# Final per-set aggregation on the tensor engine: transposes and late count products widened from 125 to 128 stationary columns

A Trainium2 kernel in raw Bass, reviewed for correctness before it was run.

## The reference

~~~python
import numpy as np
import jax
import jax.numpy as jnp
def _softmax(x, axis=-1):
    return jax.nn.softmax(x, axis=axis)
def _gelu(x):
    return jax.nn.gelu(x, approximate=True)
def _silu(x):
    return jax.nn.silu(x)
def _sigmoid(x):
    return jax.nn.sigmoid(x)
def _layernorm(x, axis=-1, eps=1e-05):
    m = jnp.mean(x, axis=axis, keepdims=True)
    v = jnp.var(x, axis=axis, keepdims=True)
    return (x - m) / jnp.sqrt(v + eps)
def _scatter_add(tgt, idx, src, axis=0):
    return tgt.at[idx].add(src)
def _segment_sum(src, seg, n):
    return jax.ops.segment_sum(src, seg, n)
kernel_name = 'mk_gnn_resnorm_d2_gnn_r8_2f79fb'
def setup_inputs(seed: int=0):
    np.random.seed(seed)
    _w = jnp.asarray
    def _rec_inputs():
        import jax
        import jax.numpy as jnp
        _gk = jax.random.key(seed)
        x = -0.0001006 + 1 * jax.random.normal(jax.random.fold_in(_gk, 1), (6250, 96), jnp.float32)
        _s = jax.random.randint(jax.random.fold_in(_gk, 2), (50000,), 0, 6250, jnp.int32)
        _d = jax.random.randint(jax.random.fold_in(_gk, 3), (50000,), 0, 6250, jnp.int32)
        _loop = jnp.arange(6250, dtype=jnp.int32)
        src = jnp.concatenate([_s, _d, _loop])
        dst = jnp.concatenate([_d, _s, _loop])
        _o = jnp.argsort(dst, stable=True)
        src = src[_o]
        dst = dst[_o]
        edge_attr_96 = -4.21973e-06 + 0.0999841 * jax.random.normal(jax.random.fold_in(_gk, 12), (106250, 96), jnp.float32)
        return (x, src, dst, edge_attr_96)
    x, src, dst, edge_attr_96 = _rec_inputs()
    def _L0_gnn_setup():
        import jax, jax.numpy as jnp
        import numpy as np
        N_NODES = 6250
        N_EDGES = 100000
        HID = 96
        def _gelu(x):
            return jax.nn.gelu(x, approximate=False)
        key = jax.random.key(seed)
        ks = jax.random.split(key, 12)
        s = 1.0 / np.sqrt(HID)
        return {'x_feat': jax.random.normal(ks[0], (N_NODES, HID), jnp.float32), 'bases': jax.random.normal(ks[1], (N_EDGES, HID), jnp.float32) * 0.1, 'W_pre': jax.random.normal(ks[2], (HID, HID), jnp.float32) * s, 'b_pre': jax.random.normal(ks[3], (HID,), jnp.float32) * s, 'W1': jax.random.normal(ks[4], (HID, HID), jnp.float32) * s, 'b1': jax.random.normal(ks[5], (HID,), jnp.float32) * s, 'W2': jax.random.normal(ks[6], (HID, HID), jnp.float32) * s, 'b2': jax.random.normal(ks[7], (HID,), jnp.float32) * s, 'src': jax.random.randint(ks[8], (N_EDGES,), 0, N_NODES, jnp.int32), 'dst': jax.random.randint(ks[9], (N_EDGES,), 0, N_NODES, jnp.int32)}
    _L0_gnn_all = _L0_gnn_setup()
    _L0_gnn_in = {k: v for k, v in _L0_gnn_all.items() if k in ('W_pre', 'b_pre', 'W1', 'b1', 'W2', 'b2')}
    del _L0_gnn_all
    def _L1_gnn_setup():
        import jax, jax.numpy as jnp
        import numpy as np
        N_NODES = 6250
        N_EDGES = 100000
        D_IN = 96
        D_OUT = 96
        key = jax.random.key(seed)
        k1, k2, k3, k4, k5, k6 = jax.random.split(key, 6)
        x = jax.random.normal(k1, (N_NODES, D_IN), dtype=jnp.float32)
        edge_index = jax.random.randint(k2, (2, N_EDGES), 0, N_NODES, dtype=jnp.int32)
        W_lin = jax.random.normal(k3, (D_OUT, D_IN), dtype=jnp.float32) * 0.1
        b_lin = jax.random.normal(k4, (D_OUT,), dtype=jnp.float32) * 0.1
        W_root = jax.random.normal(k5, (D_OUT, D_IN), dtype=jnp.float32) * 0.1
        b_root = jax.random.normal(k6, (D_OUT,), dtype=jnp.float32) * 0.1
        return {'x': x, 'edge_index': edge_index, 'W_lin': W_lin, 'b_lin': b_lin, 'W_root': W_root, 'b_root': b_root}
    _L1_gnn_all = _L1_gnn_setup()
    _L1_gnn_in = {k: v for k, v in _L1_gnn_all.items() if k in ('W_lin', 'b_lin', 'W_root', 'b_root')}
    del _L1_gnn_all
    return {'x': x, 'src': src, 'dst': dst, 'edge_attr_96': edge_attr_96, 'L0_gnn_W_pre': _L0_gnn_in['W_pre'], 'L0_gnn_b_pre': _L0_gnn_in['b_pre'], 'L0_gnn_W1': _L0_gnn_in['W1'], 'L0_gnn_b1': _L0_gnn_in['b1'], 'L0_gnn_W2': _L0_gnn_in['W2'], 'L0_gnn_b2': _L0_gnn_in['b2'], 'L1_gnn_W_lin': _L1_gnn_in['W_lin'], 'L1_gnn_b_lin': _L1_gnn_in['b_lin'], 'L1_gnn_W_root': _L1_gnn_in['W_root'], 'L1_gnn_b_root': _L1_gnn_in['b_root']}
def reference(x, src, dst, edge_attr_96, L0_gnn_W_pre, L0_gnn_b_pre, L0_gnn_W1, L0_gnn_b1, L0_gnn_W2, L0_gnn_b2, L1_gnn_W_lin, L1_gnn_b_lin, L1_gnn_W_root, L1_gnn_b_root):
    import jax
    import jax.numpy as jnp
    def _L0_gnn_ref(x_feat, bases, W_pre, b_pre, W1, b1, W2, b2, src, dst):
        import jax, jax.numpy as jnp
        import numpy as np
        N_NODES = 6250
        N_EDGES = 100000
        HID = 96
        def _gelu(x):
            return jax.nn.gelu(x, approximate=False)
        n = x_feat.shape[0]
        h = _gelu(x_feat @ W_pre + b_pre)
        msg = h[src] * bases
        aggr = jax.ops.segment_sum(msg, dst, num_segments=n)
        x = x_feat + aggr
        y = _gelu(_gelu(x @ W1 + b1) @ W2 + b2)
        return x + y
    def _L1_gnn_ref(x, edge_index, W_lin, b_lin, W_root, b_root):
        import jax, jax.numpy as jnp
        import numpy as np
        N_NODES = 6250
        N_EDGES = 100000
        D_IN = 96
        D_OUT = 96
        src, dst = (edge_index[0], edge_index[1])
        n = x.shape[0]
        deg = jax.ops.segment_sum(jnp.ones(src.shape[0], dtype=x.dtype), dst, num_segments=n)
        dinv = jax.lax.rsqrt(jnp.maximum(deg, 1.0))
        norm = dinv[src] * dinv[dst]
        h = x @ W_lin.T + b_lin
        msgs = h[src] * norm[:, None]
        agg = jax.ops.segment_sum(msgs, dst, num_segments=n)
        out = agg + x @ W_root.T + b_root
        return jax.nn.relu(out)
    edge_index = jnp.stack([src, dst])
    x = _layernorm(x + _L0_gnn_ref(x, edge_attr_96, L0_gnn_W_pre, L0_gnn_b_pre, L0_gnn_W1, L0_gnn_b1, L0_gnn_W2, L0_gnn_b2, src, dst), axis=-1)
    x = _layernorm(x + _L1_gnn_ref(x, edge_index, L1_gnn_W_lin, L1_gnn_b_lin, L1_gnn_W_root, L1_gnn_b_root), axis=-1)
    return x
_drawn_inputs = setup_inputs
def setup_inputs(seed=0):
    import zlib
    import numpy as np
    out = dict(_drawn_inputs(seed))
    spreads = {}
    factors = {'L0_gnn_b_pre': 3.805}
    for name, (base, spread) in spreads.items():
        noise = np.random.default_rng([zlib.crc32(name.encode()), seed]).standard_normal(out[name].shape)
        drawn = base * np.exp(spread * noise) if base else spread * noise
        out[name] = jnp.asarray(drawn.astype(out[name].dtype))
    for name, factor in factors.items():
        out[name] = (out[name] * factor).astype(out[name].dtype)
    return out
~~~

## The kernel before

This version passed the check below.

Parts that the change does not touch are left out, as marked.

~~~python
from contextlib import ExitStack
import concourse.bass as bass
from concourse import mybir
F32 = mybir.dt.float32
BF16 = mybir.dt.bfloat16
I32 = mybir.dt.int32
ALU = mybir.AluOpType
ACT = mybir.ActivationFunctionType
AX = mybir.AxisListType
P = 128
N_NODES, D = 6250, 96
N_EDGES = 106250
EPS = 1e-5
UT = 5
GU = 3
BODY_TILES = N_EDGES // P
REM = N_EDGES - BODY_TILES * P
UNITS = BODY_TILES // UT
TAILS = [P] * (BODY_TILES - UNITS * UT) + [REM]
ALL_UNITS = UNITS + 1
COLS = BODY_TILES + 1
WIDE = 52
GROUPS = WIDE + UNITS - WIDE * GU
GT = GU * UT
WIDE_COLS = WIDE * GT
LAST_COL = (UNITS - 1) * UT
WIN = 128
NARROW = 64
WINDOWS = -(-N_NODES // WIN)
GS, ES, MS = 8, 4, 5
EARLY = 8
EARLY_TILES = EARLY * UT
CT = 4
CN = CT * P
NT = -(-N_NODES // P)
NP = NT * P
REST = N_NODES - (NT - 1) * P
WHOLE = tuple(range(0, NT, CT)) + (NT,)
FINE = (0,) + tuple(range(3, NT - 5, CT)) + (NT - 4, NT - 2, NT)
CHUNKS = len(WHOLE) - 1
CUTS = len(FINE) - 1
BATCHES = -(-EARLY_TILES // CT)
XT_AT = (0, 1, 4, 8, CHUNKS)
PHASES = (16, 8)
RATE, RATE_LAST = 1.25, (1.5, 2, 3, 3, 5, 8)
TWO_FROM = 8
LATER = 1
ZS = 5
BY_VECTOR = 2
WD = 5
NW = N_NODES // WD
PAIRS = NW // 2
PK = -(-PAIRS // P)
WK = 2 * PK
KC = NT * WD
BP = 4
BUILDS = -(-PAIRS // BP)
GW = 25
GD = GW * WD
STORES = N_NODES // GD
DN = 2 * GD
SPANS = N_NODES // DN
PS = 8
SPLIT = 12
UPPER = N_NODES - SPLIT * DN
META_AT = 7
BUILD_AT = 9
BUILD_STEP = 0.65
CREDIT = (11.0, 14.0)
LEAST = ((124, 8), (ALL_UNITS - 12, 4), (ALL_UNITS, 2))
SETS = (0, 5, 10, 15, 20, 25, 30, 35, 40, 45, 48, 50)
FINALS = len(SETS) - 1
ROWS = (slice(0, GD // 16 * 16), slice(GD // 16 * 16, GD))
EAGER = 5
EAGER_SPANS = SETS[EAGER] // 2
LOADED = (0, 1, 2, 3, 7, 4, 5, 6)
LOAD_AT, LOAD_STEP = 116, 4
# ... lines 78 to 101 left out
def span_chunk(e):
    return next(c for c in range(CUTS) if FINE[c + 1] * P >= span_end(e))
def phases_of(c):
    return [p for p in range(PHASES[0]) if c < TWO_FROM or p not in (3, 14, 15)]
def schedule():
    order, pieces, runs = [], [], []
    added = [min(last_unit(g) + LATER, ALL_UNITS) for g in range(GROUPS)]
    steps = {u: [] for u in range(ALL_UNITS)}
    at = 0
    for c in range(CUTS - 1):
        at = max(at, added[needed(c) - 1] + 1)
        rate = RATE if c < CUTS - 7 else RATE_LAST[c - (CUTS - 7)]
        phases = phases_of(c)
        for i, p in enumerate(phases):
            steps[min(at + int(i / rate), UNITS)].append((p, c))
        at = at + int((len(phases) - 1) / rate) + 1
    known, summed, apart = 0, [0] * SPANS, [None] * SPANS
    stored = [ALL_UNITS] * STORES
# ... lines 120 to 123 left out
    def begin(e):
# ... lines 125 to 127 left out
        apart[e] = len(runs) if is_apart else None
        runs.append([e, None, is_apart, takes])
        return [(e, c, len(runs) - 1, c == summed[e], c == to - 1) for c in range(summed[e], to)]
    def emit_piece(u):
        e, c, r, first, last = open_run.pop(0)
        order.append(("piece", len(pieces)))
        pieces.append((e, c, r, first, last))
        runs[r][1] = len(pieces) - 1
        summed[e] = c + 1
        if last:
            waiting.append((u, r))
    def pick(u, least):
        best, most = None, least - 1
        for e in range(SPANS):
            ready = span_chunk(e) < known or e >= SPLIT
            if ready and stored[2 * e + 1] + 4 <= u:
                gain = FINE[upto(e)] - FINE[summed[e]]
                if gain > most:
                    best, most = e, gain
        return best
    def flush(u):
        while waiting and waiting[0][0] < u:
            order.append(("dense", waiting.pop(0)[1]))
    def next_piece(u, least):
        if not open_run:
            e = pick(u, least)
            if e is not None:
                while len(waiting) > 2:
                    order.append(("dense", waiting.pop(0)[1]))
                open_run.extend(begin(e))
        if open_run:
            emit_piece(min(u, UNITS))
    for u in range(ALL_UNITS):
        order.append(("unit", u))
        if u >= ALL_UNITS - GS:
            order.append(("back", u - (ALL_UNITS - GS)))
        if u == META_AT:
            order.append(("meta", 0))
        order += [("add", g) for g in range(GROUPS) if added[g] == u]
        flush(u)
        order += [("store", k) for k in range(STORES) if stored[k] == u]
        if u >= LOAD_AT and (u - LOAD_AT) % LOAD_STEP == 0 and (u - LOAD_AT) // LOAD_STEP < len(LOADED):
            order.append(("load", LOADED[(u - LOAD_AT) // LOAD_STEP]))
        credit += CREDIT[u > built]
        pairs = []
        for j in range(BUILDS):
            if BUILD_AT + int(j * BUILD_STEP) == u:
                order.append(("build", j))
                pairs += range(j * BP, min(j * BP + BP, PAIRS))
        slots = max(len(pairs), 2 * CT)
        for i in range(slots):
            for k, (p, c) in enumerate(steps[u]):
                if k * slots // len(steps[u]) == i:
                    order.append(("step0", p, c))
                    if p == phases_of(c)[-1]:
                        known = c + 1
            if i < len(pairs):
                order.append(("pair", pairs[i]))
                for k in range(STORES):
                    if last_pair_of(k) == pairs[i]:
# ... lines 188 to 204 left out
    for p in phases_of(CUTS - 1):
        order.append(("step0", p, CUTS - 1))
        order.extend(("step1",) + step for step in behind.get(p, ()))
    done = [x[2] for x in order if x[0:2] == ("step1", 1)]
# ... lines 209 to 220 left out
def build(nc, x, xT_in, src, dst, first, tile_first, tile_rows, edge, edge_tail, W_pre, b_pre, W1, b1, W2, b2,
          WlinT, b_lin, WrootT, b_root, out):
    with ExitStack() as ctx:
        def sb(name, shape, dt=F32):
            return ctx.enter_context(nc.sbuf_tensor(name, shape, dt))
        def sem(name):
            return ctx.enter_context(nc.semaphore(name))
        def sems(name):
            return [sem(name + "_r0"), sem(name + "_r1")]
        table = [nc.dram_tensor("table_h", (NP, D), F32).ap(),
                 nc.dram_tensor("table_t", (NP, D), F32).ap()]
        x2_hbm = nc.dram_tensor("x2_hbm", (NP, D), F32).ap()
        counts_hbm = nc.dram_tensor("counts_hbm", (STORES, P, NT * GD), BF16).ap()
        early_late = sb("early_late", [P, NT * 3 * D // 2])
        xT = early_late[0:D + 1, 0:NP]
        parts = early_late[:].bitcast(BF16).rearrange("p (a q d) -> p a q d", q=3, d=D)
        counts_raw = sb("counts_raw", [P, 2 * NT * GD // 2])
        counts = counts_raw[:].bitcast(BF16).rearrange("p (s a n) -> p s a n", s=2, n=GD)
        below = counts_raw[:, 0:WK * COLS // 2].bitcast(BF16)
# ... lines 240 to 243 left out
        piece = piece_raw[:].bitcast(BF16).rearrange("p (s h n) -> p s h n", s=PS, h=2)
        hots_raw = sb("hots_raw", [P, 2 * BP * (P + KC)])
        hots = hots_raw[:].bitcast(BF16).rearrange("p (s n) -> p s n", s=2)
        def hot_b(j):
            return hots[:, j % 2, 0:BP * P * 2].rearrange("p (i b w) -> p i b w", i=BP, w=2)
        def hot_k(j):
            return hots[:, j % 2, BP * P * 2:].rearrange("p (i k w) -> p i k w", i=BP, w=2)
        def scratch(raw, q, dt=F32):
            return raw[:, q * WK * P:(q + 1) * WK * P].bitcast(dt).rearrange("p (k e) -> p k e", e=P)
        sel, step_d, step_s = (scratch(piece_raw, q) for q in range(3))
        more_d, more_s, next_d, next_s = (scratch(hots_raw, q // 2)[:, q % 2 * PK:(q % 2 + 1) * PK] for q in range(4))
        is_next = counts_raw[:, PK * 6 * P:PK * 7 * P].rearrange("p (k e) -> p k e", e=P)
        src_i, blk_i = scratch(piece_raw, 0, I32), scratch(piece_raw, 2, I32)
        src_b, src_bf = scratch(hots_raw, 0, I32), scratch(hots_raw, 1)
        valid, key = scratch(piece_raw, 0), scratch(piece_raw, 2)
        sumT = sb("sumT", [D + 1, NP + WIN])
        kb = sb("kb", [P, 2 * WK * P], BF16)
        srcs = sb("srcs", [P, COLS], I32)
        dsts = sb("dsts", [P, COLS], I32)
        base = sb("base", [P, GROUPS], I32)
        rel = sb("rel", [P, COLS])
        taken = sb("taken", [P, GROUPS])
        ident = sb("ident", [P, P])
        iota = sb("iota", [P, 256])
        thr = sb("thr", [P, WK])
        tiles_below = sb("tiles_below", [P, PK])
        widx = sb("widx", [P, PK], I32)
        win_start = sb("win_start", [P, WINDOWS])
        w_pre = sb("w_pre", [D + 1, D])
        w1 = sb("w1", [D, D])
        b1c = sb("b1c", [D, 1])
        w2 = sb("w2", [D + 1, D])
        w_lin = sb("w_lin", [D + 1, D])
        w_root = sb("w_root", [D + 1, D])
        gath = sb("gath", [P, GS * UT, D])
        edg = sb("edg", [P, ES, UT, D])
        msg = sb("msg", [P, MS, UT, D + 1])
        onehot = sb("onehot", [P, MS, UT, WIN])
        rooms = {c: room for room, sets in ((counts_raw[:], (0, 1, 2, 3, 7)), (hots_raw[:], (4, 5, 6)),
                                            (edg[:].rearrange("p s j d -> p (s j d)"), (8, 9, 10)))
                 for c in sets}
        taken_up = {}
        last_counts = []
        for c in range(FINALS):
            tiles = 2 * tiles_of_cut(CUTS - 1) if c < EAGER else tiles_of_cut(CUTS - 1)
            words = (SETS[c + 1] - SETS[c]) * tiles * GD // 2
            at = taken_up.get(id(rooms[c]), 0)
            taken_up[id(rooms[c])] = at + words
            last_counts.append(rooms[c][:, at:at + words].bitcast(BF16).rearrange("p (h n) -> p h n", n=tiles * GD))
        colsT = sb("colsT", [D + 1, CN])
        xTc = sb("xTc", [D + 1, CN])
        xc = sb("xc", [P, CT, D])
        y1 = sb("y1", [D + 1, CN])
        y2 = sb("y2", [P, CT, D])
        x2T = sb("x2T", [D + 1, CN])
        xr = sb("xr", [P, CT, D + 1])
        stage = sb("stage", [P, ZS * UT * D])
        h_out = stage[:, 0:4 * CT * D].rearrange("p (s n) -> p s n", s=4)
        z = stage[:].rearrange("p (s t d) -> p s t d", s=ZS, d=D)
        bns = sb("bns", [P, ZS, UT, 6])
        mean = sb("mean", [P, ZS, UT])
        gap = sb("gap", [P, ZS, UT])
        gap_sq = sb("gap_sq", [P, ZS, UT])
        spread = sb("spread", [P, ZS, UT])
        inv = sb("inv", [P, ZS, UT])
        shift = sb("shift", [P, ZS, UT])
        degs = sb("degs", [P, CT])
        by_degs = sb("by_degs", [P, CT])
        by_spread = sb("by_spread", [P, CT])
        eps_degs = sb("eps_degs", [P, ZS, UT])
        slot_idx = sb("slot_idx", [P, UT], I32)
        dst_f = sb("dst_f", [P, UT])
        extent = sb("extent", [P, 8])
        worst = sb("worst", [1, 4])
        flag = sb("flag", [1, 1], I32)
        def bank(name, shape):
            return ctx.enter_context(nc.psum_tensor(name, shape, F32))
        seg = [bank(f"seg{q}", [P, 512]) for q in range(2)]
        bank_a, bank_b = (bank(f"bank_{q}", [P, 512]) for q in "ab")
        bank_q = [bank(f"bank_q{q}", [P, 512]) for q in range(3)]
        counters = bank("counters", [P, 512])
        iota_ps = counters[:, 0:WIN]
        iota_b = counters[:, WIN:WIN + P].bitcast(BF16).rearrange("p (b w) -> p b w", w=2)
        iota_k = counters[:, WIN + P:WIN + P + KC].bitcast(BF16).rearrange("p (k w) -> p k w", w=2)
        s_pad = sem("s_pad")
        s_ones = sem("s_ones")
        s_init = sem("s_init")
        s_twice = sem("s_twice")
        s_identz = sem("s_identz")
        s_const = sem("s_const")
        s_zero = sem("s_zero")
        s_base = sem("s_base")
        s_xT = [sem(f"s_xT{q}") for q in range(4)]
        s_wpre = sem("s_wpre")
# ... lines 338 to 393 left out
        s_x2 = sem("s_x2")
        s_x2t = sem("s_x2t")
        s_x2T = sem("s_x2T")
        s_tmm = sem("s_tmm")
        s_rmm = sem("s_rmm")
        s_t = sem("s_t")
        s_t1 = sem("s_t1")
        s_parts = sem("s_parts")
        s_xr = sem("s_xr")
        s_shipped = sem("s_shipped")
        s_back = [sem(f"s_back{s}") for s in range(GS)]
        s_aggn = sem("s_aggn")
        s_f = sem("s_f")
        s_shift = sem("s_shift")
        s_y = sem("s_y")
        s_y_rest = sem("s_y_rest")
        s_out = [sem(f"s_out{s}") for s in range(ZS)]
        s_stat = sems("s_stat")
        s_mean = sems("s_mean")
        s_sum = sem("s_sum")
        s_mean_v = sem("s_mean_v")
        s_var = sems("s_var")
        s_sqrt = sems("s_sqrt")
        s_inv = sems("s_inv")
        order, pieces, runs, apart = schedule()
        def before(item, *of):
            return sum(1 for x in order[:order.index(item)] if x[0:len(of)] == of)
        def added_before(item):
            return before(item, "add")
        def rooted_before(item):
            return sum(1 for x in order[:order.index(item)] if x[0] == "step0" and x[1] == phases_of(x[2])[-1])
        last_pair = order.index(("pair", PAIRS - 1))
        one_bank = sum(1 for r in range(len(runs)) if any(
            x[2] == r and order.index(("piece", q)) < last_pair for q, x in enumerate(pieces)))
        def bank_of(r):
            return 2 if r < one_bank else (r - one_bank) % 3
        def sums(r):
            return bank_q[bank_of(r)]
        def run_before(r):
            return max((v for v in range(r) if bank_of(v) == bank_of(r)), default=None)
        def set_nodes(c):
            return slice(SETS[c] * GD, SETS[c + 1] * GD)
        def chunks_of(c):
            return sum(1 for f in range(CUTS) if FINE[f] * P < set_nodes(c).stop)
        def is_apart(k):
            return apart[k // 2] is not None
        def tiles_in(c, cuts=FINE):
            return cuts[c + 1] - cuts[c]
        def again_0(step):
            for c in range(CUTS):
                for p in phases_of(c):
                    step(p, CUTS + c, c)
        def again_1(step):
            for c in range(FINALS):
                for p in range(PHASES[1]):
                    step(p, FINALS + c, c)
        def out_before(n, c):
            each = 16 * len(ROWS)
            return each * (n // FINALS * len(range(c % ZS, FINALS, ZS)) + c // ZS)
        def back_count(n, c):
            return 16 * (n // FINALS * len(range(c % GS, FINALS, GS)) + c // GS + 1)
        def x_count(n):
            return 32 * (n + 1) + 16 * ((n + 1) // CUTS)
        def nodes_of(c, cuts=FINE):
            return slice(cuts[c] * P, cuts[c + 1] * P)
        def tiles_of(c, cuts=FINE):
            return slice(cuts[c], cuts[c + 1])
        def flat(a):
            return a.rearrange("p t d -> p (t d)")
        def rows_of(tab, c, cuts=FINE):
            return tab[nodes_of(c, cuts), :].rearrange("(t p) d -> p t d", p=P)
        def by_tile(bank, tiles, d=D):
            return bank[:, 0:tiles * d].rearrange("p (t d) -> p t d", d=d)
        def place_of(c):
            return (ALL_UNITS + c) % GS
        def back(c):
            return gath[0:GD, place_of(c) * UT:place_of(c) * UT + tiles_in(c, SETS)]
        def by_rows(tab, c):
            return tab[set_nodes(c), :].rearrange("(t p) d -> p t d", p=GD)
        def by_vector(c):
            return c >= FINALS - BY_VECTOR
        def of_its_kind(n, c):
            return n // FINALS * BY_VECTOR + c - (FINALS - BY_VECTOR) if by_vector(c) else \
                n // FINALS * (FINALS - BY_VECTOR) + c
        def set_bank(c):
            return (bank_q[0], bank_q[1], bank_q[2], seg[0], seg[1], bank_a, bank_b)[c % 7]
        def turned_set(c):
            return set_bank(c)[0:GD, 0:tiles_in(c, SETS) * (D + 1)].rearrange("p (t d) -> p t d", d=D + 1)
        def per_node(v, tiles):
            return v.unsqueeze(2).to_broadcast([P, tiles, D])
        def gathers_before(u):
            return sum(16 * len(sizes(v)) for v in range(EARLY, u + 1) if v % GS == u % GS)
        def edges_landed(u):
            return sum(16 * (1 if v < UNITS else len(TAILS)) for v in range(u + 1) if v % ES == u % ES)
        def batch(b):
            return range(b * CT, min((b + 1) * CT, EARLY_TILES))
# ... lines 490 to 505 left out
        def _(sp):
# ... lines 507 to 511 left out
            sp.dma_start(dsts[:, 0:COLS - 1], dst[0]).then_inc(s_dst, 16)
            sp.dma_start(base[:], first.partition_broadcast(P)).then_inc(s_dst, 16)
            sp.dma_start(dsts[0:REM, COLS - 1:COLS], dst[1]).then_inc(s_dst, 16)
            sp.dma_start(srcs[:, EARLY_TILES:COLS - 1], src[0][:, EARLY_TILES:]).then_inc(s_src, 16)
# ... lines 516 to 525 left out
            def load_x(n, c):
                if n > 0:
                    sp.wait_ge(s_zx, n)
                whole = tiles_in(c) - (c == CUTS - 1)
                sp.dma_start(xc[:, 0:whole], x[FINE[c] * P:(FINE[c] + whole) * P, :].rearrange("(t p) d -> p t d", p=P)
                             ).then_inc(s_xc, 16)
                cols = min(tiles_in(c) * P, N_NODES - FINE[c] * P)
                sp.dma_start(xTc[0:D, 0:cols], xT_in[:, FINE[c] * P:FINE[c] * P + cols]).then_inc(s_xc, 16)
                if c == CUTS - 1:
                    sp.dma_start(xc[0:REST, whole], x[N_NODES - REST:N_NODES, :]).then_inc(s_xc, 16)
# ... lines 536 to 553 left out
            def load_piece(q):
# ... lines 555 to 557 left out
                if q >= PS:
                    sp.wait_ge(s_used, q - PS + 1)
                cols = slice(FINE[c] * GD, FINE[c + 1] * GD)
                sp.dma_start(piece[:, q % PS, :, 0:tiles_in(c) * GD],
                             counts_hbm[2 * e:2 * e + 2, :, cols].rearrange("h b n -> b h n")
                             ).then_inc(s_piece[q % PS], 16)
            def load_last(c):
# ... lines 565 to 571 left out
                else:
                    sp.wait_ge(s_msg, ALL_UNITS)
                cols = slice(FINE[CUTS - 2 if c < EAGER else CUTS - 1] * GD, NT * GD)
                sp.dma_start(last_counts[c], counts_hbm[SETS[c]:SETS[c + 1], :, cols].rearrange("h b n -> b h n")
                             ).then_inc(s_load[c], 16)
            def load_back(n, c):
                sp.wait_ge(s_xr, 16 * (n // FINALS * CUTS + chunks_of(c)))
                if c >= GS:
                    sp.wait_ge(s_f, n - GS + 1)
# ... lines 581 to 649 left out
        def _(pool):
            pool.iota(iota[:], [[1, 256]], base=0, channel_multiplier=0,
                      allow_small_or_imprecise_dtypes=True)
            pool.iota(thr[:].rearrange("p (k w) -> p k w", w=2), [[2 * P * WD, PK], [WD, 2]], base=0,
                      channel_multiplier=2 * WD, allow_small_or_imprecise_dtypes=True)
            pool.memset(ident[:], 0.0).then_inc(s_identz, 1)
            pool.wait_ge(s_identz, 1)
            pool.affine_select(out=ident[:], in_=ident[:], compare_op=ALU.not_equal, fill=1.0, base=0,
# ... lines 658 to 825 left out
        def general_dve(dve, r, rows):
            if r == 0:
                dve.memset(sumT[:], 0.0).then_inc(s_cleared, 1)
                dve.wait_ge(s_cleared, 1)
                dve.wait_ge(s_const, 2)
# ... lines 831 to 867 left out
        def node_stage_0(dve, p, n, c):
# ... lines 869 to 932 left out
            if p == phases_of(c)[-1]:
                dve.wait_ge(s_rmm, n + 1)
                dve.wait_ge(s_x1, n + 1)
                if n < CUTS:
                    dve.wait_ge(s_add, added_before(("step0", p, c)))
                dve.tensor_copy(sumT[0:D, nodes_of(c)], second_bank(c)[0:D, 0:tiles * P]).then_inc(s_base, 1)
        def node_stage_1(dve, p, n, c):
            s, tiles = c % ZS, tiles_in(c, SETS)
# ... lines 941 to 983 left out
        def _(dve):
# ... lines 985 to 1011 left out
            for c in range(CUTS):
                if taken_at[c + 1] > taken_at[c]:
                    dve.memset(taken[:, taken_at[c]:taken_at[c + 1]], float(P * FINE[c]))
            dve.memset(sumT[:], 0.0).then_inc(s_zero, 1)
            dve.wait_ge(s_dst, 3 * 16)
            dve.memset(rel[:], 0.0).then_inc(s_rel, 1)
# ... lines 1018 to 1075 left out
            def add(g):
# ... lines 1077 to 1084 left out
                if rooted_before(("add", g)) > 0:
                    dve.wait_ge(s_base, rooted_before(("add", g)))
                w = reach(g)
                dve.tensor_tensor(sumT[:, bass.ds(b, w)], sumT[:, bass.ds(b, w)],
# ... lines 1089 to 1155 left out
            def dense(r):
# ... lines 1157 to 1161 left out
                else:
                    total = sumT[0:D, e * DN:e * DN + DN]
                    dve.wait_ge(s_base, span_chunk(e) + 1)
                    dve.wait_ge(s_add, added_before(("dense", r)))
                if r > 0:
                    dve.wait_ge(s_dense, r)
                if takes is not None:
                    dve.tensor_tensor(total, total, high, ALU.add).then_inc(s_taken, 1)
                    dve.wait_ge(s_taken, sum(1 for v in runs[:r + 1] if v[3] is not None))
                dve.wait_ge(s_used, q + 1)
                if is_apart and not any(v[0] == e and v[2] for v in runs[:r]):
# ... lines 1173 to 1199 left out
        def _(pe):
            pe.wait_ge(s_wpre, 32)
            def hold(semaphore, value):
                pe.wait_ge(semaphore, value)
                pe.ldweights(w_pre[:].bitcast(BF16)[:, 0:P])
            parts_known = [0]
            def hold_parts(c):
                if c + 1 > parts_known[0]:
                    hold(s_parts, c + 1)
                    parts_known[0] = c + 1
            def product(bank, left_T, w, tiles):
# ... lines 1211 to 1214 left out
            for c in range(CHUNKS):
                if c in XT_AT:
                    hold(s_xT[XT_AT.index(c)], 16)
                    hold(s_ones, XT_AT.index(c) + 1)
                if c >= 2:
                    pe.wait_ge(s_h, c - 1)
# ... lines 1221 to 1223 left out
            for b in range(BATCHES + 1):
                if b < BATCHES:
                    if b > 0:
                        hold(s_xrows_kept, b)
                    pe.wait_ge(s_xrows[b], 16 * len(batch(b)))
                    for t, tile in enumerate(batch(b)):
                        last = pe.transpose(bank_a[0:D, t * P:(t + 1) * P], gath[:, tile, :], ident[:])
                    last.then_inc(s_xrows_turned, 1)
                if b > 0:
                    c = CHUNKS + b - 1
                    if b == BATCHES:
                        hold(s_xrows_kept, b)
                    pe.wait_ge(s_h, c - 1)
                    product((bank_b, bank_q[0])[c % 2], (x2T, y1)[(b - 1) % 2], w_pre, len(batch(b - 1))
# ... lines 1238 to 1240 left out
            def unit(u):
                g = group_of(u)
                hold(s_oh, u + 1)
                if u == first_unit(g) and g >= 2:
                    hold(s_add, g - 1)
                pe.wait_ge(s_msg, u + 1)
                n = len(sizes(u))
# ... lines 1248 to 1254 left out
            def turn_windows():
                hold(s_h, CHUNKS + BATCHES)
                pe.wait_ge(s_merge, 8)
                banks = (bank_q[0], bank_q[1], bank_q[2], bank_a, bank_b)
                for i in range(2 * WK):
                    last = pe.transpose(banks[i // 4][:, i % 4 * P:(i % 4 + 1) * P],
                                        (key, src_bf)[i // WK][:, i % WK, :], ident[:])
                    if i % 4 == 3:
                        last.then_inc(s_turned, 1)
                hold(s_kb, 4)
                pe.wait_ge(s_ext, 4)
                for q, col in enumerate((3, 4, 5, 2)):
                    last = pe.transpose(bank_a[0:1, q * P:(q + 1) * P], extent[:, col:col + 1], ident[:])
                last.then_inc(s_extT, 1)
            def count_pair(m):
                j, i = m // BP, m % BP
                if i == 0:
                    hold(s_hots, j + 1)
                if m < 3:
                    pe.wait_ge(s_kb, (1, 2, 5)[m])
# ... lines 1275 to 1280 left out
            def begin_run(r):
                if run_before(r) is not None:
                    hold(s_dense, run_before(r) + 1)
                elif bank_of(r) == 2:
                    hold(s_kb, 3)
                else:
                    hold(s_kept, PAIRS)
            def sum_piece(q):
                e, c, r, first, last = pieces[q]
                if first:
                    begin_run(r)
                hold_parts(c)
                pe.wait_ge(s_piece[q % PS], 16 * (q // PS + 1))
                for i in range(tiles_in(c)):
                    rows = piece[:, q % PS, :, i * GD:(i + 1) * GD]
                    for part in range(3):
                        mm = pe.matmul(sums(r)[0:D, 0:DN], parts[:, FINE[c] + i, part, :], rows,
                                       start=(first and i == 0 and part == 0),
                                       stop=(last and i == tiles_in(c) - 1 and part == 2))
                mm.then_inc(s_used, 1)
            def step_0(p, n, c):
                tiles = tiles_in(c)
                if p == 1:
                    if n > 0:
                        hold(s_t, n)
                        hold(s_base, n)
                    else:
                        hold(s_kb, 5)
                        hold(s_flag, 1)
                    pe.wait_ge(s_x1, n + 1)
                    pe.matmul(bank_a[0:D, 0:tiles * P], w1[:], colsT[0:D, 0:tiles * P],
                              start=True, stop=True).then_inc(s_y1mm, 1)
                if p == (1 if c >= TWO_FROM else 3):
                    if c < TWO_FROM:
                        pe.wait_ge(s_y1, n + 1)
                    else:
                        pe.wait_ge(s_kept, PAIRS)
                    for t in range(tiles):
                        last = pe.transpose(second_bank(c)[:, t * (D + 1):(t + 1) * (D + 1)],
                                            colsT[:, t * P:(t + 1) * P], ident[0:D + 1, 0:D + 1])
                    last.then_inc(s_x1n, 1)
                if p == 5:
                    if c < TWO_FROM:
                        hold(s_zx, n + 1)
                    pe.wait_ge(s_y1, n + 1)
                    product(bank_a, y1, w2, tiles).then_inc(s_y2mm, 1)
                if p == 10:
                    pe.wait_ge(s_x2, n + 1)
                    for t in range(tiles):
                        last = pe.transpose(second_bank(c)[0:D + 1, t * P:(t + 1) * P], xr[:, t, :], ident[:])
                    last.then_inc(s_x2t, 1)
                if p == 12:
                    pe.wait_ge(s_x2T, n + 1)
                    product(bank_a, x2T, w_lin, tiles).then_inc(s_tmm, 1)
                if p == (12 if c >= TWO_FROM else 14):
                    if c < TWO_FROM:
                        pe.wait_ge(s_t, n + 1)
                    pe.matmul(second_bank(c)[0:D, 0:tiles * P], w_root[:], x2T[:, 0:tiles * P],
                              start=True, stop=True).then_inc(s_rmm, 1)
            def turn_set(n, c):
                if n < FINALS:
                    hold(s_dense, len(runs))
                    hold(s_add, GROUPS)
                    hold(s_base, chunks_of(c))
                else:
                    pe.wait_ge(s_ladd[1], ALL_UNITS * WINDOWS + 1)
                if c >= 7:
                    hold(s_f, n - 6)
                elif c >= 5:
                    hold(s_t, n // FINALS * CUTS + CUTS)
                    hold(s_base, n // FINALS * CUTS + CUTS)
                tiles = tiles_in(c, SETS)
                for t in range(tiles):
                    k = SETS[c] + t
                    last = pe.matmul(set_bank(c)[0:GD, t * (D + 1):(t + 1) * (D + 1)],
                                     sumT[:, k * GD:(k + 1) * GD], ident[0:D + 1, 0:D + 1], start=(t == 0),
                                     stop=(n >= FINALS and t == tiles - 1), is_transpose=True)
                    if n < FINALS and is_apart(k):
                        last = pe.matmul(set_bank(c)[0:GD, t * (D + 1):t * (D + 1) + D],
                                         upper[:, k * GD - SPLIT * DN:(k + 1) * GD - SPLIT * DN], ident[0:D, 0:D],
                                         start=False, stop=False)
                return last
            def add_counts(c, f):
                hold_parts(f)
                pe.wait_ge(s_load[c], 16)
                first = FINE[CUTS - 2 if c < EAGER else CUTS - 1]
                tiles = tiles_in(c, SETS)
                for t in reversed(range(tiles)):
                    if f < CUTS - 1 and (SETS[c] + t) // 2 >= EAGER_SPANS:
                        continue
                    for i in range(FINE[f], FINE[f + 1]):
                        for part in range(3):
                            last = pe.matmul(set_bank(c)[0:GD, t * (D + 1):t * (D + 1) + D],
                                             last_counts[c][:, t, (i - first) * GD:(i - first + 1) * GD],
                                             parts[:, i, part, :], start=False,
                                             stop=((f, t, i, part) == (CUTS - 1, 0, NT - 1, 2)))
                return last
            def step_1(p, n, c):
                if p == 0:
                    last = turn_set(n, c)
                    if n >= FINALS:
                        last.then_inc(s_aggn, 1)
                if p == 1 and n < FINALS:
                    add_counts(c, CUTS - 2)
                if p == 2 and n < FINALS:
                    add_counts(c, CUTS - 1).then_inc(s_aggn, 1)
            for item in order:
                what = item[0]
                if what == "unit":
                    unit(item[1])
                elif what == "meta":
                    turn_windows()
                elif what == "pair":
                    count_pair(item[1])
                elif what == "piece":
                    sum_piece(item[1])
                elif what == "step0":
                    step_0(item[1], item[2], item[2])
                elif what == "step1":
                    step_1(item[1], item[2], item[2])
            flag_reg = left_flag(pe)
            with pe.If_ne(flag_reg, 0):
                for r in range(2):
                    rows = (D + 1, D)[r]
                    def general_unit(g, ks, r=r, rows=rows):
                        tiles = len(ks)
                        with pe.Fori(0, WINDOWS) as w:
                            if r == 0:
                                pe.wait_ge(s_lmsg, g + 2)
                            else:
                                pe.wait_ge(s_lgath[1], g * (16 * UT) + 16 * tiles)
                            pe.wait_ge(s_loh[r], g * WINDOWS + w + 1)
                            pe.wait_ge(s_ladd[r], g * WINDOWS + w + 1)
                            for j, k in enumerate(ks):
                                values = msg[0:k, 0, j, 0:rows] if r == 0 else gath[0:k, j, 0:rows]
                                last = pe.matmul(seg[0][0:rows, 0:WIN], values, onehot[0:k, 0, j, :],
# ... lines 1417 to 1422 left out
def kernel(**inputs):
# ... lines 1424 to 1436 left out
    arrays = {
        "x": a["x"], "xT": a["x"].T,
        "src_body": src_body, "src_tail": src_tail, "dst_body": dst_body, "dst_tail": dst_tail,
        "first": a["dst"][[first_unit(g) * UT * P for g in range(GROUPS)]], "tile_first": a["dst"][::P],
        "tile_rows": np.concatenate([rows[t:COLS + t] for t in range(3) for rows in (dst_rows, src_rows)], axis=1),
        "edge": edge_body.reshape(UNITS * P, UT * D), "edge_tail": a["edge_attr_96"][UNITS * UT * P:],
# ... lines 1443 to 1450 left out
    d = {k: nc.dram_tensor(f"in_{k}", v.shape, mybir.dt.from_np(v.dtype), kind="ExternalInput").ap()
         for k, v in arrays.items()}
    out = nc.dram_tensor("out_y", (N_NODES, D), F32, kind="ExternalOutput").ap()
    build(nc, d["x"], d["xT"], (d["src_body"], d["src_tail"]), (d["dst_body"], d["dst_tail"]),
          d["first"], d["tile_first"], d["tile_rows"], d["edge"], d["edge_tail"], d["W_pre"], d["b_pre"],
          d["W1"], d["b1"], d["W2"], d["b2"],
          d["WlinT"], d["b_lin"], d["WrootT"], d["b_root"], out)
# ... lines 1458 to 1460 left out
~~~

## The change

The last stage turns each 125-node tile of `sumT` into rows and adds the late neighbour counts as bf16 products. The change gives those products a full 128-column stationary operand, so that the bf16 weight loads can take the fast path. The three extra columns come from whatever follows in memory and land in PSUM partitions 125 to 127, which no later step reads. Each loaded count set gets two words of slack behind it, the transpose is widened so the accumulation covers the same partitions, and the wait on the base sums allows for the three extra nodes.

~~~diff
--- before.py
+++ after.py
@@ -282,15 +282,16 @@
         rooms = {c: room for room, sets in ((counts_raw[:], (0, 1, 2, 3, 7)), (hots_raw[:], (4, 5, 6)),
                                             (edg[:].rearrange("p s j d -> p (s j d)"), (8, 9, 10)))
                  for c in sets}
         taken_up = {}
-        last_counts = []
+        last_counts, full_width = [], []
         for c in range(FINALS):
             tiles = 2 * tiles_of_cut(CUTS - 1) if c < EAGER else tiles_of_cut(CUTS - 1)
             words = (SETS[c + 1] - SETS[c]) * tiles * GD // 2
             at = taken_up.get(id(rooms[c]), 0)
-            taken_up[id(rooms[c])] = at + words
+            taken_up[id(rooms[c])] = at + words + 2
             last_counts.append(rooms[c][:, at:at + words].bitcast(BF16).rearrange("p (h n) -> p h n", n=tiles * GD))
+            full_width.append(rooms[c][:, at:at + words + 2].bitcast(BF16))
         colsT = sb("colsT", [D + 1, CN])
         xTc = sb("xTc", [D + 1, CN])
         xc = sb("xc", [P, CT, D])
         y1 = sb("y1", [D + 1, CN])
@@ -432,10 +433,10 @@
         def run_before(r):
             return max((v for v in range(r) if bank_of(v) == bank_of(r)), default=None)
         def set_nodes(c):
             return slice(SETS[c] * GD, SETS[c + 1] * GD)
-        def chunks_of(c):
-            return sum(1 for f in range(CUTS) if FINE[f] * P < set_nodes(c).stop)
+        def chunks_of(c, more=0):
+            return sum(1 for f in range(CUTS) if FINE[f] * P < set_nodes(c).stop + more)
         def is_apart(k):
             return apart[k // 2] is not None
         def tiles_in(c, cuts=FINE):
             return cuts[c + 1] - cuts[c]
@@ -1340,9 +1341,9 @@
             def turn_set(n, c):
                 if n < FINALS:
                     hold(s_dense, len(runs))
                     hold(s_add, GROUPS)
-                    hold(s_base, chunks_of(c))
+                    hold(s_base, chunks_of(c, P - GD))
                 else:
                     pe.wait_ge(s_ladd[1], ALL_UNITS * WINDOWS + 1)
                 if c >= 7:
                     hold(s_f, n - 6)
@@ -1351,10 +1352,10 @@
                     hold(s_base, n // FINALS * CUTS + CUTS)
                 tiles = tiles_in(c, SETS)
                 for t in range(tiles):
                     k = SETS[c] + t
-                    last = pe.matmul(set_bank(c)[0:GD, t * (D + 1):(t + 1) * (D + 1)],
-                                     sumT[:, k * GD:(k + 1) * GD], ident[0:D + 1, 0:D + 1], start=(t == 0),
+                    last = pe.matmul(set_bank(c)[:, t * (D + 1):(t + 1) * (D + 1)],
+                                     sumT[:, k * GD:k * GD + P], ident[0:D + 1, 0:D + 1], start=(t == 0),
                                      stop=(n >= FINALS and t == tiles - 1), is_transpose=True)
                     if n < FINALS and is_apart(k):
                         last = pe.matmul(set_bank(c)[0:GD, t * (D + 1):t * (D + 1) + D],
                                          upper[:, k * GD - SPLIT * DN:(k + 1) * GD - SPLIT * DN], ident[0:D, 0:D],
@@ -1368,11 +1369,12 @@
                 for t in reversed(range(tiles)):
                     if f < CUTS - 1 and (SETS[c] + t) // 2 >= EAGER_SPANS:
                         continue
                     for i in range(FINE[f], FINE[f + 1]):
+                        at = (t * (NT - first) + i - first) * GD
                         for part in range(3):
-                            last = pe.matmul(set_bank(c)[0:GD, t * (D + 1):t * (D + 1) + D],
-                                             last_counts[c][:, t, (i - first) * GD:(i - first + 1) * GD],
+                            last = pe.matmul(set_bank(c)[:, t * (D + 1):t * (D + 1) + D],
+                                             full_width[c][:, at:at + P],
                                              parts[:, i, part, :], start=False,
                                              stop=((f, t, i, part) == (CUTS - 1, 0, NT - 1, 2)))
                 return last
             def step_1(p, n, c):
~~~

## The check

The check is the build for the chip, then a run in the instruction-level simulator with its race detector on. The run must end, and the outputs must be finite and agree with the reference within bounds. The ways it can end:

A. it passes
B. a data race: two accesses to the same memory (SBUF, PSUM or DRAM) that nothing orders, a PSUM bank conflict among them
C. a semaphore race: a wait that different increments can meet, or an increment or clear that is not ordered with a wait and can change what the wait sees
D. deadlock or hang: instructions wait on each other for ever, whether the build finds the cycle, the simulator stops, or the run times out
E. NaN or inf turns up in an output or on the way
F. wrong values: finite, but they differ from the reference by more than the check allows
G. a read of memory that was never written or still holds another tile's data, or an access out of bounds
H. the build refuses the kernel: no space, an operand or instruction that the hardware rules do not allow, or a check of the builder such as low-precision accumulation
I. the chip stops the program with an error

## The review, before the run

The purpose is sound: the Trainium skill's TensorE page says fast weight load applies to 128 weights in a dtype other than fp32. What needs checking is what the three extra columns read and where they land.

**Bounds and layout, safe.** `FINE` ends 43, 45, 47, 49.
- Sets 0 to 4 hold four tiles per store, so `words` is 1250. Sets 5 to 8 hold two, so 625. Sets 9 and 10 take 375 and 250.
- With the slack, `counts_raw` uses 5635 of 6125 words, `hots_raw` 2506 of 2984, and `edg` 1256 of 1920.
- The furthest read ends at `2*words + 3` bf16 elements, and `full_width` has `2*words + 4`. No read reaches the next set.
- `at = (t * (NT - first) + i - first) * GD` matches the old `[h, tiles*GD]` layout. Odd starts existed before.
- `sumT[:, k * GD:k * GD + P]` ends at column 6253 of 6400.

**`sumT` ordering, safe.** DVE writes it; PE waits for `hold(s_dense, len(runs))`, `hold(s_add, GROUPS)` and the base count. No `FINE[f]*P` falls in the three nodes after any set end (625, 1250, …, 5000, 5625, 6000, 6250). So `chunks_of(c, P - GD)` equals the old value: no new race, no new deadlock. Pad columns 6250 to 6252 are cleared and belong to the last chunk.

**PSUM, safe.** The transpose covers 128 partitions with `start=(t == 0)`, so rows 125 to 127 are written before the `start=False` products add to them. The `upper` product stays at `0:GD`, which is legal. All four quadrants were touched already. Bank reuse keeps `hold(s_f, n - 6)`, or the `s_t` and `s_base` holds. `turned_set` reads only `0:GD`.

**Ordering of the slack words, apparently safe.** PE has passed `s_kept`, `s_hots` and `s_msg` at their final values, and `s_load[c]` follows. Earlier writers of all three rooms are therefore ordered before the read. Semaphore increments are unchanged. The shift of a few words moves no set into a new slot of `counts`, `hots` or `edg`.

**Contents of the slack words, doubtful.** `load_last` fills `last_counts[c]` only; nothing writes the slack. The last `(t, i)` of each set reads three stale bf16 values per partition.
- In `counts_raw` these are old bf16 counts, which are finite.
- In `hots_raw` they are old bf16 one-hot values, also finite.
- Sets 8, 9 and 10 live in `edg`, declared fp32 and filled with edge attributes. Their slack is at words 625–626, 1002–1003 and 1254–1255, inside edge slots 1 and 2. This memory was written, so it is no uninitialised read, but it is read through `.bitcast(BF16)`.

The three elements read are the low half of the first word, its high half, and the low half of the second. A low half is 16 nearly random mantissa bits. As bf16, its exponent is all ones about once in 256. There are 2 × 128 × 3 = 768 such halves, so about three are expected to be NaN or Inf; the chance of none is near 5%.

Multiplied by `parts[:, NT - 1, part, :]`, each poisons one row among 125 to 127 at `t = tiles - 1`. Even a zero factor gives NaN.

Rows 0 to 124 are independent of those columns, so the final output stays right. The question is whether the run tolerates a matmul that writes a non-finite value to PSUM. The existing `pe.ldweights(w_pre[:].bitcast(BF16)[:, 0:P])` reads similar garbage but produces no output, so it does not settle this. Clearing the slack of the three `edg` sets before the products would remove the risk.

**Least trusted:** `full_width.append(rooms[c][:, at:at + words + 2].bitcast(BF16))` for the sets in `edg`.

Chances: A 0.34, B 0.04, C 0.01, D 0.01, E 0.50, F 0.03, G 0.04, H 0.02, I 0.01.
Forecast: E.

## The result

The version produced NaN or inf.

~~~text
NonfiniteError: edg has 2 nan elements, 0.01220703125%
~~~

## The repair

A later version passed the same check. Against the failing version:

~~~diff
--- before.py
+++ after.py
@@ -282,21 +282,21 @@
         rooms = {c: room for room, sets in ((counts_raw[:], (0, 1, 2, 3, 7)), (hots_raw[:], (4, 5, 6)),
                                             (edg[:].rearrange("p s j d -> p (s j d)"), (8, 9, 10)))
                  for c in sets}
         taken_up = {}
         last_counts, full_width = [], []
         for c in range(FINALS):
             tiles = 2 * tiles_of_cut(CUTS - 1) if c < EAGER else tiles_of_cut(CUTS - 1)
             words = (SETS[c + 1] - SETS[c]) * tiles * GD // 2
             at = taken_up.get(id(rooms[c]), 0)
-            taken_up[id(rooms[c])] = at + words + 2
+            taken_up[id(rooms[c])] = at + words
             last_counts.append(rooms[c][:, at:at + words].bitcast(BF16).rearrange("p (h n) -> p h n", n=tiles * GD))
-            full_width.append(rooms[c][:, at:at + words + 2].bitcast(BF16))
+            full_width.append(rooms[c][:, at:at + words].bitcast(BF16))
         colsT = sb("colsT", [D + 1, CN])
         xTc = sb("xTc", [D + 1, CN])
         xc = sb("xc", [P, CT, D])
         y1 = sb("y1", [D + 1, CN])
         y2 = sb("y2", [P, CT, D])
         x2T = sb("x2T", [D + 1, CN])
         xr = sb("xr", [P, CT, D + 1])
         stage = sb("stage", [P, ZS * UT * D])
         h_out = stage[:, 0:4 * CT * D].rearrange("p (s n) -> p s n", s=4)
@@ -1365,21 +1365,22 @@
                 hold_parts(f)
                 pe.wait_ge(s_load[c], 16)
                 first = FINE[CUTS - 2 if c < EAGER else CUTS - 1]
                 tiles = tiles_in(c, SETS)
                 for t in reversed(range(tiles)):
                     if f < CUTS - 1 and (SETS[c] + t) // 2 >= EAGER_SPANS:
                         continue
                     for i in range(FINE[f], FINE[f + 1]):
                         at = (t * (NT - first) + i - first) * GD
+                        wide = P if at + P <= tiles * (NT - first) * GD else GD
                         for part in range(3):
-                            last = pe.matmul(set_bank(c)[:, t * (D + 1):t * (D + 1) + D],
-                                             full_width[c][:, at:at + P],
+                            last = pe.matmul(set_bank(c)[0:wide, t * (D + 1):t * (D + 1) + D],
+                                             full_width[c][:, at:at + wide],
                                              parts[:, i, part, :], start=False,
                                              stop=((f, t, i, part) == (CUTS - 1, 0, NT - 1, 2)))
                 return last
             def step_1(p, n, c):
                 if p == 0:
                     last = turn_set(n, c)
                     if n >= FINALS:
                         last.then_inc(s_aggn, 1)
                 if p == 1 and n < FINALS:
~~~

## Which parts matter

Each of these was run through the same check:

- only the part of the repair at lines 291 to 293 (from `taken_up[id(rooms[c])] = at + words + 2`) of the failing version: was refused by the build ("IndexError: slice (Some(2375), Some(2503), None) for dimension 1 is out of range [0, 2500] for [128, 2500] /   line 1200, in build: @block.tensor /   line 1402, in _: step_1(item[1], item[2], item[2])")
- only the part of the repair at lines 1374 to 1376 (from `for part in range(3):`) of the failing version: passed the check

## Why

The fault is in the pair of lines that widen the operand of the late count products. `full_width.append(rooms[c][:, at:at + words + 2].bitcast(BF16))` adds two words behind each set. The product then reads `full_width[c][:, at:at + P]`, which is 128 columns where a tile has only `GD` = 125.

For every block but the last of a set, the three extra columns are the first three of the next block of the same set, which are loaded counts. For the last block, `at` is `2*words - 125`, so the read covers elements `2*words` to `2*words + 2`. The load fills `last_counts[c]` only, so those three elements keep whatever the room held before.

For sets 8, 9 and 10 the room is `edg`, an fp32 buffer used for edge attributes. Set 8 takes 625 words, so its slack is words 625 and 626. Set 9 starts at 627 and takes 375, so its slack is 1002 and 1003. Set 10 starts at 1004 and takes 250, so its slack is 1254 and 1255. Through `.bitcast(BF16)`, the three elements are the low half, the high half and the next low half of fp32 numbers.

The high half is a finite truncated value. A low half is fp32 mantissa bits. Read as bf16, it is NaN when its eight exponent bits are all ones and its seven mantissa bits are not all zero. That is about one low half in 258. One such read holds 2 × 128 = 256 low halves, so about one NaN is expected.

The message fits this. It names `edg`, and 2 elements at 0.01220703125% means 2 out of 16384, which is 128 × 128. That is the size of the stationary operand `full_width[c][:, at:at + P]`. The tool therefore objected to the operand as read, not to an output.

In the repair, the part at lines 1374 to 1376 is the cure. `wide = P if at + P <= tiles * (NT - first) * GD else GD` keeps 128 columns while they stay inside the loaded set and falls back to 125 for the last block. Run alone, it passed the check, although the two slack words were still allocated. No stale byte is read any more, so this removes the cause and does not merely hide it. The price is that the last block of each set no longer has a 128-column weight load.

The part at lines 291 to 293 takes the slack away. Alone it was refused by the build: slice 2375 to 2503 is out of range for `[128, 2500]`. That is a five-tile set with four blocks per tile, where `at` = 19 × 125 = 2375. It is a clean-up that works only together with the other part.

The widened transpose of `sumT` and the `chunks_of(c, P - GD)` wait remain in the repaired version. They have nothing to do with the fault.

The evidence does not settle which of sets 8, 9 and 10 raised the error, nor in which columns the two NaNs lay. It also does not show whether the stale slack in `counts_raw` and `hots_raw` could ever raise the same error. Clearing the slack words of the three `edg` sets before the products is another possible repair, not run.

## On a chip

On what is shown, only the checker objects. The Trainium skill's TensorE page gives a matmul as `lhsT.T @ rhs`, so a NaN in stationary columns 125 to 127 reaches only output partitions 125 to 127. In the code, `turned_set` takes `set_bank(c)[0:GD, ...]` and with 11 sets over seven banks no later-numbered set uses the banks of sets 8, 9 and 10; no chip run is shown.

## The review in hindsight

The review was right in both the letter and the cause. The deciding step was to ask what fills the slack: "`load_last` fills `last_counts[c]` only; nothing writes the slack." It then separated the rooms by what they had held before. It worked out the words 625–626, 1002–1003 and 1254–1255 of `edg` and counted the low halves that decode as NaN or Inf. Its estimate of about three over three sets agrees with two found in one read.

One detail was off. The review put the open question as "whether the run tolerates a matmul that writes a non-finite value to PSUM". The message names `edg`, and its percentage fits a 128 × 128 view, so the input operand was checked. With the question put at the output, it left 0.34 to passing, having noted that rows 0 to 124 do not depend on those columns.

It was right that the existing `pe.ldweights(w_pre[:].bitcast(BF16)[:, 0:P])` settles nothing. That line reads fp32 halves in the version that passed, yet the matmul operand here was refused.

## What to carry to other kernels

When an operand is padded to a full width, list what each extra column holds on every trip, the last block included, and what the buffer held before in its other dtype. An fp32 word seen as two bf16 values has a low half of raw mantissa bits, and among a few hundred of them a NaN is likely when the values use the whole mantissa. That the extra results are never read does not help if the operand itself is checked. Use the wide form only where every column it reads was loaded or cleared for it, and the exact width elsewhere.
